# A change to a kernel

A Trainium2 kernel in Tile for eight cores. Each change is traced through the code before it is run; then its result is given, and at the end why.

## The inputs

From the reference program:

~~~python
kernel_name = 'mk_adj_preln_d4_adj_r2_681554'
~~~

The reference program's inputs, by name, type and shape, before any split over the cores:

~~~text
x: bfloat16 [4096, 128]
adj: bfloat16 [4096, 4096]
L0_gnn_kernel: bfloat16 [128, 128]
L0_gnn_bias: bfloat16 [128]
L0_gnn_beta: bfloat16 [4096]
L1_gnn_H_v: bfloat16 [128, 1]
L2_gnn_W: bfloat16 [128, 256]
L2_gnn_b: bfloat16 [128]
L3_gnn_Wq: bfloat16 [128, 128]
L3_gnn_bq: bfloat16 [128]
L3_gnn_Wk: bfloat16 [128, 128]
L3_gnn_bk: bfloat16 [128]
L3_gnn_Wv: bfloat16 [128, 128]
L3_gnn_bv: bfloat16 [128]
L3_gnn_Ws: bfloat16 [128, 128]
L3_gnn_bs: bfloat16 [128]
L3_gnn_Wb: bfloat16 [384, 1]
~~~

## The kernel

This version passes the check below. Lines that stand in the diff are not repeated here, as marked.

~~~python
import concourse.bass as bass
import concourse.tile as tile
from concourse import mybir
from concourse.bass_isa import ReduceOp
BF = mybir.dt.bfloat16
F32 = mybir.dt.float32
I32 = mybir.dt.int32
AF = mybir.ActivationFunctionType
OP = mybir.AluOpType
AX = mybir.AxisListType
PE, DVE, ACT = mybir.EngineType.PE, mybir.EngineType.DVE, mybir.EngineType.Activation
GROUPS = [list(range(8))]
BIG = 3.0e38
DLO, DHI = 1e-30, 1e34
SHARD = ("core_a", "core_b", "hbm")
def input_shard_spec():
    return {"x": (SHARD, None), "adj": (SHARD, None), "L0_gnn_beta": (SHARD,)}
def kernel(tc, ins, outs):
    nc = tc.nc
    ins = {k: v[tuple(slice(None) for _ in v.shape)] for k, v in ins.items()}
    out = outs[0][:, :] if not isinstance(outs[0], bass.AP) else outs[0]
    x, adj = ins["x"], ins["adj"]
    V, S, T, G = nc.vector, nc.scalar, nc.tensor, nc.gpsimd
    ds = bass.ds
    cms = []
    def pool(name, bufs=1):
# ... lines 27 to 33 stand in the diff
                      in_=x.rearrange("(b p i) f -> p b i f", b=2, i=2))
    def load(eng, name, shape, src):
        t = cp.tile(shape, BF, name=name)
        eng.dma_start(out=t[:], in_=src)
        return t
    S.preload_act_table_set("natural_log_exp_and_others")
    kern = load(nc.scalar, "kern", [128, 128], ins["L0_gnn_kernel"])
    adjv = adj.rearrange("(b p i) m -> p b i m", b=2, i=2)
    CH = [(0, c * 1024, 1024) for c in range(4)] + [(1, c * 1024, 1024) for c in range(3)] + [(1, 3072, 512), (1, 3584, 512)]
    adjn = [nat.tile([128, 2, w], BF, name=f"adjn{n}") for n, (_, _, w) in enumerate(CH)]
# ... lines 44 to 50 stand in the diff
                in_=ins["L0_gnn_beta"].rearrange("(b p i) -> p b i", b=2, i=2))
    bias_b = load(nc.gpsimd, "bias_b", [128, 128], ins["L0_gnn_bias"].unsqueeze(0).to_broadcast([128, 128]))
    hv_b = load(nc.gpsimd, "hv_b", [128, 128], ins["L1_gnn_H_v"].rearrange("f o -> o f").to_broadcast([128, 128]))
    ident = cp.tile([128, 128], BF, name="ident")
    V.memset(ident[:], 0.0)
    G.affine_select(out=ident[:], in_=ident[:], compare_op=OP.not_equal, fill=1.0, base=0,
                    pattern=[[-1, 128]], channel_multiplier=1)
    ident32 = cp.tile([128, 128], F32, name="ident32")
    V.tensor_copy(out=ident32[:], in_=ident[:])
    junk = cp.tile([128, 512], BF, name="junk")
    V.memset(junk[:], 0.0)
    eps_t = cp.tile([128, 1], F32, name="eps_t")
    V.memset(eps_t[:], 1e-5)
    pl0 = cp.tile([128, 4, 130], BF, name="pl0")
    all0 = nat.tile([128, 8, 4, 130], BF, name="all0")
    V.memset(pl0[:, :, 128:130], 1.0)
    pl1 = [cp.tile([128, 2, 132], BF, name=f"pl1{b}") for b in range(2)]
    for b in range(2):
        G.memset(pl1[b][:, :, 128:130], 1.0)
    ones32 = cp.tile([128, 32], BF, name="ones32")
    G.memset(ones32[:], 1.0)
    ones_row = cp.tile([1, 128], BF, name="ones_row")
    G.memset(ones_row[:], 1.0)
    adjT = bp.tile([128, 32, 512], BF, name="adjT")
    msk = bp.tile([128, 32, 512], BF, name="msk")
    all1 = [bp.tile([128, 8, 2, 132], BF, name=f"all1{b}") for b in range(2)]
    def stats(xs, js):
        st = wp.tile([128, len(js), 6], F32, name=f"st{len(js)}")
        mv = wp.tile([128, len(js), 2], F32, name=f"mv{len(js)}{js[0]}")
        for n, j in enumerate(js):
# ... lines 81 to 106 stand in the diff
            for i, (d, s) in enumerate(pairs):
                incs.append(cc.remote_dma_broadcast_einops(d, s, remote_sem=cc.sems[i], repeat=pat))
            for i, (d, s) in enumerate(pairs):
                cc.wait_inc(cc.sems[i], incs[i], acquire=[d])
    def unsafe(den, n, cnt, tag):
        cl = wp.tile([128, n], F32, name=f"cl{tag}")
# ... lines 113 to 118 stand in the diff
        flagi = wp.tile([1, 1], I32, name=f"flagi{tag}")
        V.tensor_copy(out=flagi[:], in_=flag[:])
        return flagi
    def If(flagi):
        return tc.If(nc.values_load(flagi[:], min_val=0, max_val=4096), preferred_fallthrough_block=False)
    x1 = cp.tile([128, 4, 128], F32, name="x1")
    x2 = cp.tile([128, 4, 128], F32, name="x2")
    x3 = cp.tile([128, 4, 128], F32, name="x3")
    pl2 = [cp.tile([128, 2, 128], BF, name=f"pl2{b}") for b in range(2)]
    base = cp.tile([128, 4, 128], F32, name="base")
    dgb = cp.tile([128, 4, 128], BF, name="dgb")
    order = [(r, j) for b in range(2) for r in range(8) for j in (2 * b, 2 * b + 1)]
    with tc.psum_pool(name="psa", bufs=1) as pa, tc.psum_pool(name="pst", bufs=4) as pt, \
            tc.manual_schedule(engines={PE, ACT}):
        def tq():
            return pt.tile([128, 4, 128], F32, name="tq")
        acc0 = [pa.tile([128, 2, 130], F32, name=f"acc0{b}") for b in range(2)]
        acc1 = [pa.tile([128, 2, 130], F32, name=f"acc1{b}") for b in range(2)]
        def dummy(n):
            for _ in range(n):
                jp = tq()
                T.matmul(jp[:].rearrange("p k n -> p (k n)"), lhsT=junk[:, 0:128], rhs=junk[:], start=True, stop=True)
        def zero(acc, stop=False):
            T.matmul(acc[:].rearrange("p i f -> p (i f)"), lhsT=junk[:, 0:128], rhs=junk[:, 0:260], start=not stop, stop=stop)
        a0 = all0[:].rearrange("p r j f -> p (r j) f")
        def trans(n, acts):
            b, c0, w = CH[n]
            nb, k0 = w // 256, c0 // 128
            src = adjn[n][:].rearrange("p i m -> p (i m)").bitcast(F32).rearrange("p (i m) -> p i m", i=2)
            for i in range(2):
                j = 2 * b + i
                t = tq()
                for k in range(nb):
                    T.transpose(t[:, k, :], src[:, i, k * 128:(k + 1) * 128], ident32[:])
                tb = t[:].rearrange("p k n -> p (k n)").bitcast(BF).rearrange("p (k n i) -> p k i n", n=128, i=2)
                dst = adjT[:, k0:k0 + 2 * nb, j * 128:(j + 1) * 128].rearrange("p (k i) n -> p k i n", i=2)
                (S.copy if acts[i] else V.tensor_copy)(out=dst, in_=tb[:, 0:nb])
        dummy(8)
        h0 = wp.tile([128, 4, 128], BF, name="h")
# ... lines 158 to 173 stand in the diff
        G.tensor_tensor(out=dgb[:], in0=ident[:].unsqueeze(1).to_broadcast([128, 4, 128]),
                        in1=beta[:].unsqueeze(2).to_broadcast([128, 4, 128]), op=OP.mult)
        G.tensor_tensor(out=base[:], in0=xb[:], in1=bias_b[:].unsqueeze(1).to_broadcast([128, 4, 128]), op=OP.add)
        def mm0(n):
            b, c0, w = CH[n]
            for i in range(2):
                j = 2 * b + i
                for kt in range(c0 // 128, (c0 + w) // 128):
                    T.matmul(acc0[b][:, i, 0:129], lhsT=adjT[:, kt, j * 128:(j + 1) * 128], rhs=a0[:, kt, 0:129],
                             start=False, stop=False)
        def fin0(b):
            for i in range(2):
                j = 2 * b + i
                T.matmul(acc0[b][:, i, 0:129], lhsT=dgb[:, j, :], rhs=pl0[:, j, 0:129], start=False, stop=(i == 1))
            rd = wp.tile([128, 2], F32, name=f"rd0{b}")
            V.reciprocal(out=rd[:], in_=acc0[b][:, :, 128])
            for i in range(2):
                V.scalar_tensor_tensor(out=x1[:, 2 * b + i, :], in0=acc0[b][:, i, 0:128], scalar=rd[:, i:i + 1],
                                       in1=base[:, 2 * b + i, :], op0=OP.mult, op1=OP.add)
            return stats(x1[:], (2 * b, 2 * b + 1))
        def post0(b, mv):
            yield from norm_steps(x1[:], [pl1[b][:, i, 0:128] for i in range(2)], (2 * b, 2 * b + 1), mv)
            for i in range(2):
                sc = wp.tile([128, 128], F32, name=f"sc{i}")
# ... lines 198 to 204 stand in the diff
        for n in range(4):
            mm0(n)
        mv = fin0(0)
        trans(4, (1, 0))
        for _ in post0(0, mv):
            pass
        trans(5, (1, 1))
        mm0(4)
        trans(6, (1, 0))
        mm0(5)
        trans(7, (1, 0))
        mm0(6)
        trans(8, (1, 0))
# ... lines 218 to 225 stand in the diff
        w2, wk, wq, wv, ws = lc[:, 0:2, :].rearrange("p a f -> p (a f)"), lc[:, 2, :], lc[:, 3, :], lc[:, 4, :], lc[:, 5, :]
        wb_b = lc[:, 6:9, :].rearrange("p a f -> p (a f)")
        b2, bv, bs = lc[0:1, 9, :], lc[:, 10, :], lc[:, 11, :]
        bq, wbp = lc[:, 12, 0:1], lc[:, 13, 0:2]
        def late_constants():
            V.tensor_copy(out=lc[0:1, :, 0:1], in_=pl1[1][0:1, 0, 0:14].unsqueeze(2))
            for dst, src in ((w2, ins["L2_gnn_W"]), (wk, ins["L3_gnn_Wk"]), (wq, ins["L3_gnn_Wq"]), (wv, ins["L3_gnn_Wv"]),
                             (ws, ins["L3_gnn_Ws"]), (wb_b, ins["L3_gnn_Wb"].rearrange("f o -> o f").to_broadcast([128, 384])),
                             (b2, ins["L2_gnn_b"].unsqueeze(0)), (bv, ins["L3_gnn_bv"].unsqueeze(0).to_broadcast([128, 128])),
                             (bs, ins["L3_gnn_bs"].unsqueeze(0).to_broadcast([128, 128])), (bq, ins["L3_gnn_bq"].unsqueeze(1))):
                nc.sync.dma_start(out=dst, in_=src)
            wbv = ins["L3_gnn_Wb"].rearrange("(g c h) o -> h c (g o)", g=3, h=4)
            for h in range(4):
                for g in range(2):
                    nc.sync.dma_start(out=wbp[32 * h:32 * h + 32, g:g + 1], in_=wbv[h, :, 2 * g:2 * g + 1])
        w2T = cp.tile([128, 2, 128], BF, name="w2T")
        def mm1(e, src, last=False):
            for j in range(4):
                T.matmul(acc1[j // 2][:, j % 2, 0:129], lhsT=e[:, j * 128:(j + 1) * 128], rhs=src[:, 0:129],
                         start=False, stop=last and j % 2 == 1)
        def unit1(n):
            r, jj = order[n]
            kt = 4 * r + jj
            src = all1[jj // 2][:, r, jj % 2, :]
            e = w1.tile([128, 512], BF, name="e")
            S.activation(out=e[:], in_=adjT[:, kt, :], func=AF.Exp, scale=src.bitcast(F32)[:, 65:66])
            V.tensor_tensor(out=e[:], in0=e[:], in1=msk[:, kt, :], op=OP.min)
            mm1(e, src, n == 31)
        chain = post0(1, mv)
        for n in range(32):
            unit1(n)
            if n in (5, 6, 7):
                next(chain, None)
            if n == 8:
                late_constants()
            if n == 26:
                tp2 = tq()
                tp2b = tp2[:, 0, :].bitcast(BF).rearrange("p (i f) -> p i f", i=2)
                for i in range(2):
                    T.transpose(tp2b[:, i, :], w2[:, i * 128:(i + 1) * 128], ident[:])
                V.tensor_copy(out=w2T[:], in_=tp2b)
        dn1 = wp.tile([128, 4], F32, name="dn1")
        rd1 = wp.tile([128, 4], F32, name="rd1")
        def den1():
            for b in range(2):
                V.reciprocal(out=rd1[:, 2 * b:2 * b + 2], in_=acc1[b][:, :, 128])
        def out1(b):
            for i in range(2):
# ... lines 274 to 288 stand in the diff
                M = fp.tile([128, 512], F32, name="M")
                V.memset(R[:], -BIG)
                def logit(r, j):
                    mn = fp.tile([128, 512], F32, name="mn")
                    a = adjT[:, ds(r * 4 + j, 1), :].rearrange("p k n -> p (k n)")
                    src = all1[j // 2][:, ds(r, 1), j % 2, :].rearrange("p r f -> p (r f)")
                    V.tensor_scalar(out=mn[:], in0=a, scalar1=0.0, scalar2=-1e30, op0=OP.is_equal, op1=OP.mult)
                    V.scalar_tensor_tensor(out=mn[:], in0=a, scalar=src.bitcast(F32)[:, 65:66], in1=mn[:],
                                           op0=OP.mult, op1=OP.add)
                    return mn, src
                with tc.For_i(0, 8, 1) as r:
                    for j in range(4):
                        mn, _ = logit(r, j)
                        V.tensor_max(out=R[:], in0=R[:], in1=mn[:])
                G.partition_all_reduce(M[:], R[:], 128, ReduceOp.max)
                for b in range(2):
                    zero(acc1[b])
                with tc.For_i(0, 8, 1) as r:
                    for j in range(4):
                        mn, src = logit(r, j)
                        V.tensor_sub(out=mn[:], in0=mn[:], in1=M[:])
                        e = fp.tile([128, 512], BF, name="ef")
                        S.activation(out=e[:], in_=mn[:], func=AF.Exp)
                        mm1(e, src)
# ... lines 313 to 328 stand in the diff
                  in_=ident[:].rearrange("p (h c) -> p h c", h=4))
    wAp = cp.tile([128, 1], F32, name="wAp")
    G.tensor_tensor(out=wAp[:], in0=wbp[:, 0:1], in1=wbp[:, 1:2], op=OP.add)
    sel = cp.tile([128, 4], F32, name="sel")
    G.tensor_copy(out=sel[:], in_=ident[:].rearrange("p (h c) -> p h c", h=4)[:, :, 0])
    selb = cp.tile([128, 4], F32, name="selb")
    V.tensor_reduce(out=selb[:], in_=ident[:].rearrange("p (h c) -> p h c", h=4), axis=AX.X, op=OP.add)
    G.tensor_tensor(out=perm[:, 128:132], in0=selb[:], in1=wAp[:].to_broadcast([128, 4]), op=OP.mult)
    bqf = cp.tile([128, 1], F32, name="bqf")
    G.tensor_copy(out=bqf[:], in_=bq)
    wB = cp.tile([128, 128], F32, name="wB")
    G.tensor_tensor(out=wB[:], in0=wb_b[:, 128:256], in1=wb_b[:, 256:384], op=OP.subtract)
    plk = [cp.tile([128, 256], BF, name=f"plk{b}") for b in range(2)]
    plv = [cp.tile([128, 2, 128], BF, name=f"plv{b}") for b in range(2)]
    pl4 = [cp.tile([128, 2, 128], BF, name=f"pl4{b}") for b in range(2)]
    allk = [late.tile([128, 8, 256], BF, name=f"allk{b}") for b in range(2)]
    allv = [late.tile([128, 8, 2, 128], BF, name=f"allv{b}") for b in range(2)]
    all4 = [late.tile([128, 8, 2, 128], BF, name=f"all4{b}") for b in range(2)]
    qT = cp.tile([128, 512], BF, name="qT")
    xr = cp.tile([128, 4, 128], F32, name="xr")
    nz0 = cp.tile([128, 4], F32, name="nz0")
    sm = 1.0 / (32.0 ** 0.5)
    ov = out.rearrange("(r b p i) f -> b p r i f", r=8, b=2, i=2)
    with tc.psum_pool(name="psb", bufs=1) as pa, tc.psum_pool(name="pss", bufs=1) as ps, \
            tc.tile_pool(name="w3", bufs=10) as w3, tc.manual_schedule(engines={PE, ACT}):
        ring, turn = ["s0", "s1", "s2"], 0
        def slot():
            nonlocal turn
            turn += 1
            return ps.tile([128, 2, 512], F32, name=ring[turn % len(ring)])
# ... lines 359 to 365 stand in the diff
                for i in range(2):
# ... lines 367 to 377 stand in the diff
            S.copy(out=aggT[:, 2 * b:2 * b + 2, :].rearrange("p j f -> p (j f)"), in_=agg[b][:, 0:256])
        def ypre(b):
            y = slot()
            for i in range(2):
                T.matmul(y[:, i, 0:128], lhsT=ones_row[:], rhs=b2, start=True, stop=False)
                T.matmul(y[:, i, 0:128], lhsT=h2T[:, 2 * b + i, :], rhs=w2T[:, 0, :], start=False, stop=False)
            return y
        h3 = [wp.tile([128, 2, 128], BF, name=f"h3{b}") for b in range(2)]
        def post2(b, y):
            js = slice(2 * b, 2 * b + 2)
            for i in range(2):
# ... lines 389 to 398 stand in the diff
        def vproj(b):
            vp = bank(1)[:, 0:256].rearrange("p (i f) -> p i f", i=2)
            for i in range(2):
                T.matmul(vp[:, i, :], lhsT=h3T[b][:, i, :], rhs=wv, start=True, stop=True)
            V.tensor_tensor(out=plv[b][:], in0=vp, in1=bv.unsqueeze(1).to_broadcast([128, 2, 128]), op=OP.add)
            gather([(allk[b][:], plk[b][:]), (allv[b][:].rearrange("p r j f -> p r (j f)"), plv[b][:].rearrange("p j f -> p (j f)"))],
                   "R p f -> S p R f")
        def qproj(b):
            qp = slot()[:, 0, 0:256]
            T.matmul(qp, lhsT=wq, rhs=h3T[b][:].rearrange("p j f -> p (j f)"), start=True, stop=True)
            V.tensor_scalar(out=qT[:, 256 * b:256 * b + 256], in0=qp, scalar1=bqf[:], scalar2=None, op0=OP.add)
        def rproj(b):
            js = slice(2 * b, 2 * b + 2)
            rp = slot()[:, 0, 0:256].rearrange("p (i f) -> p i f", i=2)
            for i in range(2):
                T.matmul(rp[:, i, :], lhsT=h3T[b][:, i, :], rhs=ws, start=True, stop=True)
            V.tensor_tensor(out=xr[:, js, :], in0=rp, in1=bs.unsqueeze(1).to_broadcast([128, 2, 128]), op=OP.add)
            for i in range(2):
# ... lines 417 to 429 stand in the diff
        mm2(1, 1, range(2, 8))
# ... lines 431 to 446 stand in the diff
        def zero3(nd, n, stop=False):
            for a in nd:
                T.matmul(a[:, 0:n], lhsT=junk[:, 0:128], rhs=junk[:, 0:n], start=not stop, stop=stop)
        kts = [4 * r + j for r, j in order]
        NP = 6
        pairs = [(kts[2 * n], kts[2 * n + 1]) for n in range(NP)]
        units = [(p, 0) for p in pairs] + [(kt, None) for kt in kts[2 * NP:]] + [(p, 1) for p in pairs]
        es = {}
        def kof(kt, h):
            j = kt % 4
            return allk[j // 2][32 * h:32 * h + 32, kt // 4, (j % 2) * 128:(j % 2) * 128 + 128]
        def raw(what, b, hp):
            s = slot()
            for n, kt in enumerate([what] if b is None else what):
                cols = slice(0, 512) if b is None else half(b)
                w = cols.stop - cols.start
                for i in range(2):
                    h = 2 * hp + i
                    T.matmul(s[:, i, n * w:n * w + w], lhsT=kof(kt, h), rhs=qT[32 * h:32 * h + 32, cols],
                             start=True, stop=True)
            return s
        def half(b):
            return slice(256 * b, 256 * b + 256)
        def scores(u):
            what, b = units[u]
            for hp in range(2):
                s = raw(what, b, hp)
                e = w3.tile([128, 2, 512], BF, name="e3")
                S.activation(out=e[:], in_=s[:], func=AF.Exp, scale=sm)
                m = msk[:, what, :] if b is None else msk[:, what[0]:what[0] + 2, half(b)]
# ... lines 477 to 541 stand in the diff
                M = fp.tile([128, 4, 256], F32, name="M")
                Rf, Mf = (a[:].rearrange("p h n -> p (h n)") for a in (R, M))
                V.memset(R[:], -BIG)
                def dyn(r, j):
                    ss = [slot(), slot()]
                    k = fp.tile([128, 1, 128], BF, name="kc")
                    V.tensor_copy(out=k[:], in_=allk[j // 2][:, ds(r, 1), (j % 2) * 128:(j % 2) * 128 + 128])
                    for h in range(4):
                        T.matmul(ss[h // 2][:, h % 2, 0:256], lhsT=k[32 * h:32 * h + 32, 0, :],
                                 rhs=qT[32 * h:32 * h + 32, half(b)], start=True, stop=True)
                    return [s[:, :, 0:256] for s in ss]
                def kt_of(t, r, j):
                    return t[:, ds(r * 4 + j, 1), half(b)].rearrange("p k n -> p (k n)")
                with tc.For_i(0, 8, 1) as r:
                    for j in range(4):
                        s = dyn(r, j)
                        mn = fp.tile([128, 256], F32, name="mn")
                        V.tensor_scalar(out=mn[:], in0=kt_of(adjT, r, j), scalar1=0.0, scalar2=-BIG,
                                        op0=OP.is_equal, op1=OP.mult)
                        l = fp.tile([128, 4, 256], F32, name="l")
                        for hp in range(2):
                            V.scalar_tensor_tensor(out=l[:, 2 * hp:2 * hp + 2, :], in0=s[hp], scalar=sm,
                                                   in1=mn[:].unsqueeze(1).to_broadcast([128, 2, 256]), op0=OP.mult, op1=OP.add)
                        V.tensor_max(out=R[:], in0=R[:], in1=l[:])
                G.partition_all_reduce(Mf, Rf, 128, ReduceOp.max)
                nd = accumulators(256, [bank(0), bank(1)])
                with tc.For_i(0, 8, 1) as r:
                    for j in range(4):
                        s = dyn(r, j)
                        l = fp.tile([128, 4, 256], F32, name="l")
                        for hp in range(2):
                            h2 = slice(2 * hp, 2 * hp + 2)
                            V.scalar_tensor_tensor(out=l[:, h2, :], in0=s[hp], scalar=sm, in1=M[:, h2, :],
                                                   op0=OP.mult, op1=OP.subtract)
                        e = fp.tile([128, 4, 256], BF, name="ef")
                        S.activation(out=e[:], in_=l[:], func=AF.Exp)
                        V.tensor_tensor(out=e[:], in0=e[:], in1=kt_of(msk, r, j).unsqueeze(1).to_broadcast([128, 4, 256]),
                                        op=OP.min)
                        v = fp.tile([128, 1, 128], BF, name="vc")
                        V.tensor_copy(out=v[:], in_=allv[j // 2][:, ds(r, 1), j % 2, :])
                        av1(nd, slice(0, 256), v[:, 0, :], lambda h: e[:, h, :])
                zero3(nd, 256, stop=True)
                V.tensor_copy(out=flat(oT[b]), in_=nd[0][:, 0:256])
                V.tensor_copy(out=flat(dT[b]), in_=nd[1][:, 0:256])
            tail(b, safe=True)
        def store(b):
            gather([(all4[b][:], pl4[b][:])], "R p j f -> S p R j f")
            for q in range(2):
                (nc.sync, nc.scalar)[q].dma_start(out=ov[b, :, 4 * q:4 * q + 4], in_=all4[b][:, 4 * q:4 * q + 4])
        U = len(units)
# ... lines 592 to 627 stand in the diff
~~~

## The check

Each version is built for the chip and then run in the instruction-level simulator with its race detector on. The run must end, and the outputs must be finite and agree with the reference within bounds. A version can fail by a data race, a semaphore race, a deadlock, NaN or inf, wrong values, a read of memory that it has not written, or a refusal by the build. The simulator fills memory that was never written with NaN and refuses most reads of bytes that still belong to an earlier tile. Tile gives a tile its slot at its first write; tiles of one tag take their slots in the order in which the code first writes them, while other ready work may be reordered; a deadlock over slots is found when the kernel is built.

## Change 1, to the kernel above

~~~diff
--- before.py
+++ after.py
@@ -27,7 +27,7 @@
         cm = tc.tile_pool(name=name, bufs=bufs)
         cms.append(cm)
         return cm.__enter__()
-    cp, bp, wp, w1 = pool("const"), pool("big"), pool("work"), pool("w1", 4)
+    cp, bp, wp, w1 = pool("const"), pool("big"), pool("work"), pool("w1", 8)
     nat = pool("nat")
     xb = cp.tile([128, 4, 128], BF, name="xb")
     nc.sync.dma_start(out=xb[:].rearrange("p (b i) f -> p b i f", i=2),
@@ -44,7 +44,7 @@
     def load_adj(n):
         b, c0, w = CH[n]
         nc.sync.dma_start(out=adjn[n][:], in_=adjv[:, b, :, c0:c0 + w])
-    for n in range(4):
+    for n in range(3):
         load_adj(n)
     beta = cp.tile([128, 4], BF, name="beta")
     nc.gpsimd.dma_start(out=beta[:].rearrange("p (b i) -> p b i", i=2),
@@ -81,26 +81,37 @@
             V.bn_stats(out=st[:, n, :], in_=xs[:, j, :])
             V.bn_aggr(out=mv[:, n, :], in_=st[:, n, :])
         return mv
-    def norm_steps(xs, houts, js, mv):
+    def rstd_of(js, mv):
         k = f"{len(js)}{js[0]}"
         lnv = wp.tile([128, len(js)], F32, name="lnv" + k)
         S.activation(out=lnv[:], in_=mv[:, :, 1], func=AF.Ln, bias=eps_t[:])
         yield
         rstd = wp.tile([128, len(js)], F32, name="rstd" + k)
         S.activation(out=rstd[:], in_=lnv[:], func=AF.Exp, scale=-0.5)
-        yield
+        return rstd
+    def apply_norm(xs, houts, js, mv, rstd, relu=True):
+        k = f"{len(js)}{js[0]}"
         nb = wp.tile([128, len(js)], F32, name="nb" + k)
         V.scalar_tensor_tensor(out=nb[:], in0=mv[:, :, 0], scalar=-1.0, in1=rstd[:], op0=OP.mult, op1=OP.mult)
         for n, j in enumerate(js):
             if n % 2 == 0:
                 V.tensor_scalar(out=houts[n], in0=xs[:, j, :], scalar1=rstd[:, n:n + 1],
                                 scalar2=nb[:, n:n + 1], op0=OP.mult, op1=OP.add)
-                V.tensor_scalar(out=houts[n], in0=houts[n], scalar1=0.0, scalar2=None, op0=OP.max)
+                if relu:
+                    V.tensor_scalar(out=houts[n], in0=houts[n], scalar1=0.0, scalar2=None, op0=OP.max)
             else:
-                S.activation(out=houts[n], in_=xs[:, j, :], func=AF.Relu, bias=nb[:, n:n + 1], scale=rstd[:, n:n + 1])
-    def norm(xs, houts, js):
-        for _ in norm_steps(xs, houts, js, stats(xs, js)):
-            pass
+                S.activation(out=houts[n], in_=xs[:, j, :], func=AF.Relu if relu else AF.Identity,
+                             bias=nb[:, n:n + 1], scale=rstd[:, n:n + 1])
+    def norm_steps(xs, houts, js, mv, relu=True):
+        rstd = yield from rstd_of(js, mv)
+        yield
+        apply_norm(xs, houts, js, mv, rstd, relu)
+    def run(steps):
+        while True:
+            try:
+                next(steps)
+            except StopIteration as e:
+                return e.value
     def gather(pairs, pat):
         with tc.collective(replica_groups=GROUPS, shared_outs=[d for d, _ in pairs], sems=len(pairs)) as cc:
             incs = []
@@ -113,6 +124,7 @@
         V.tensor_scalar(out=cl[:], in0=den, scalar1=DLO, scalar2=DHI, op0=OP.max, op1=OP.min)
         bad = wp.tile([128, n], BF, name=f"bad{tag}")
         V.tensor_tensor(out=bad[:], in0=cl[:], in1=den, op=OP.not_equal)
+        yield
         T.matmul(cnt, lhsT=ones32[:, 0:1], rhs=bad[:], start=True, stop=True)
         flag = wp.tile([1, 1], F32, name=f"flag{tag}")
         V.tensor_reduce(out=flag[:], in_=cnt, axis=AX.X, op=OP.add)
@@ -158,16 +170,17 @@
         tp = tq()
         tpb = tp[:, 0:2, :].rearrange("p k n -> p (k n)").bitcast(BF).rearrange("p (j n) -> p j n", j=4)
         hT = wp.tile([128, 4, 128], BF, name="hT")
-        norm(xb[:], [h0[:, j, :] for j in range(4)], range(4))
+        run(norm_steps(xb[:], [h0[:, j, :] for j in range(4)], range(4), stats(xb[:], range(4)), False))
         for j in range(4):
             T.transpose(tpb[:, j, :], h0[:, j, :], ident[:])
-        S.copy(out=hT[:], in_=tpb)
-        trans(0, (1, 0))
+        S.activation(out=hT[:, 0:2, :], in_=tpb[:, 0:2, :], func=AF.Relu)
+        V.tensor_scalar(out=hT[:, 2:4, :], in0=tpb[:, 2:4, :], scalar1=0.0, scalar2=None, op0=OP.max)
         g0p = tq()
         for j in range(4):
             T.matmul(g0p[:, j, :], lhsT=hT[:, j, :], rhs=kern[:], start=True, stop=True)
-        V.tensor_copy(out=pl0[:, :, 0:128], in_=g0p[:])
-        for n in range(4, len(CH)):
+        V.tensor_copy(out=pl0[:, 2:4, 0:128], in_=g0p[:, 2:4, :])
+        S.copy(out=pl0[:, 0:2, 0:128], in_=g0p[:, 0:2, :])
+        for n in range(3, len(CH)):
             V.tensor_copy(out=adjn[n][0:1, 0, 0:1], in_=pl0[0:1, 3, 127:128])
             load_adj(n)
         gather([(all0[:], pl0[:])], "R p j f -> S p R j f")
@@ -198,7 +211,7 @@
                 V.scalar_tensor_tensor(out=sc[:], in0=pl1[b][:, i, 0:128], scalar=1.0, in1=hv_b[:], op0=OP.mult,
                                        op1=OP.mult, accum_out=pl1[b][:].bitcast(F32)[:, i, 65:66])
             gather([(all1[b][:].bitcast(I32), pl1[b][:].bitcast(I32))], "R p j f -> S p R j f")
-        for n in range(1, 4):
+        for n in range(4):
             trans(n, (1, 0))
         for a in acc0 + acc1:
             zero(a)
@@ -218,8 +231,8 @@
         mm0(7)
         mm0(8)
         mv = fin0(1)
-        for c in range(8):
-            ks = slice(4 * c, 4 * c + 4)
+        for c in range(16):
+            ks = slice(2 * c, 2 * c + 2)
             V.tensor_scalar(out=msk[:, ks, :], in0=adjT[:, ks, :], scalar1=0.0, scalar2=BIG,
                             op0=OP.not_equal, op1=OP.mult)
         lc = cp.tile([128, 14, 128], BF, name="lc")
@@ -274,15 +287,18 @@
                 j = 2 * b + i
                 V.scalar_tensor_tensor(out=x2[:, j, :], in0=acc1[b][:, i, 0:128], scalar=rd1[:, j:j + 1],
                                        in1=x1[:, j, :], op0=OP.mult, op1=OP.add)
-            norm(x2[:], [pl2[b][:, i, :] for i in range(2)], (2 * b, 2 * b + 1))
+            mv = stats(x2[:], (2 * b, 2 * b + 1))
+            return mv, run(rstd_of((2 * b, 2 * b + 1), mv))
+        def fin1(b, mv, rstd):
+            apply_norm(x2[:], [pl2[b][:, i, :] for i in range(2)], (2 * b, 2 * b + 1), mv, rstd)
         den1()
         cnt = tq()
         for b in range(2):
             V.tensor_copy(out=dn1[:, 2 * b:2 * b + 2], in_=acc1[b][:, :, 128])
         dummy(2)
-        flag1 = unsafe(dn1[:], 4, cnt[0:1, 0, 0:4], "1")
-        dummy(3)
-        out1(0)
+        flag1 = run(unsafe(dn1[:], 4, cnt[0:1, 0, 0:4], "1"))
+        dummy(2)
+        mv, rstd = out1(0)
         with If(flag1):
             with tc.tile_pool(name="fb1", bufs=1) as fp:
                 R = fp.tile([128, 512], F32, name="R")
@@ -313,16 +329,22 @@
                 for b in range(2):
                     zero(acc1[b], stop=True)
             den1()
-            out1(0)
-        dummy(6)
-        all2 = [None, None]
-        late = None
+            mv2, rstd2 = out1(0)
+            V.tensor_copy(out=mv[:], in_=mv2[:])
+            V.tensor_copy(out=rstd[:], in_=rstd2[:])
+        fin1(0, mv, rstd)
+        dummy(4)
+        h2T = cp.tile([128, 4, 128], BF, name="h2T")
+        tp2 = tq()[:, 0, :].bitcast(BF)
+        for i in range(2):
+            T.transpose(tp2[:, i * 128:(i + 1) * 128], pl2[0][:, i, :], ident[:])
+        S.copy(out=h2T[:, 0:2, :].rearrange("p j f -> p (j f)"), in_=tp2)
         nat_cm = cms.pop()
         nat_cm.__exit__(None, None, None)
         late = pool("late")
         all2 = [late.tile([128, 8, 2, 128], BF, name=f"all2{b}") for b in range(2)]
         gather([(all2[0][:], pl2[0][:])], "R p j f -> S p R j f")
-        out1(1)
+        fin1(1, *out1(1))
         gather([(all2[1][:], pl2[1][:])], "R p j f -> S p R j f")
     perm = cp.tile([128, 132], BF, name="perm")
     G.tensor_copy(out=perm[:, 0:128].rearrange("p (c h) -> p h c", h=4),
@@ -359,7 +381,6 @@
         def bank(n):
             return pa.tile([128, 512], F32, name=("num", "dn")[n])
         agg = [bank(b) for b in range(2)]
-        h2T = wp.tile([128, 4, 128], BF, name="h2T")
         aggT = wp.tile([128, 4, 128], BF, name="aggT")
         def mm2(pb, b, rs):
             for r in rs:
@@ -367,11 +388,14 @@
                     T.matmul(agg[b][:, 0:256], lhsT=all2[pb][:, r, i, :],
                              rhs=adjT[:, 4 * r + 2 * pb + i, 256 * b:256 * b + 256],
                              start=(pb == 0 and r == 0 and i == 0), stop=(pb == 1 and r == 7 and i == 1))
-        def transposed(dst, srcs):
+        def transposed(dst, srcs, relu=False):
             t = slot()[:, 0, 0:128].bitcast(BF)
             for i in range(2):
                 T.transpose(t[:, i * 128:(i + 1) * 128], srcs[i], ident[:])
-            V.tensor_copy(out=dst, in_=t)
+            if relu:
+                V.tensor_scalar(out=dst, in0=t, scalar1=0.0, scalar2=None, op0=OP.max)
+            else:
+                V.tensor_copy(out=dst, in_=t)
         def tr2(b):
             transposed(h2T[:, 2 * b:2 * b + 2, :].rearrange("p j f -> p (j f)"), [pl2[b][:, i, :] for i in range(2)])
         def aggcopy(b):
@@ -389,10 +413,10 @@
                 T.matmul(y[:, i, 0:128], lhsT=aggT[:, 2 * b + i, :], rhs=w2T[:, 1, :], start=False, stop=True)
             V.scalar_tensor_tensor(out=x3[:, js, :], in0=y[:, :, 0:128], scalar=0.0, in1=x2[:, js, :], op0=OP.max, op1=OP.add)
             j2 = (2 * b, 2 * b + 1)
-            return norm_steps(x3[:], [h3[b][:, i, :] for i in range(2)], j2, stats(x3[:], j2))
+            return norm_steps(x3[:], [h3[b][:, i, :] for i in range(2)], j2, stats(x3[:], j2), False)
         h3T = [wp.tile([128, 2, 128], BF, name=f"h3T{b}") for b in range(2)]
         def kproj(b):
-            transposed(h3T[b][:].rearrange("p j f -> p (j f)"), [h3[b][:, i, :] for i in range(2)])
+            transposed(h3T[b][:].rearrange("p j f -> p (j f)"), [h3[b][:, i, :] for i in range(2)], True)
             kp = bank(0)[:, 0:256]
             T.matmul(kp, lhsT=wk, rhs=h3T[b][:].rearrange("p j f -> p (j f)"), start=True, stop=True)
             V.tensor_copy(out=plk[b][:], in_=kp)
@@ -417,13 +441,13 @@
                 zt = wp.tile([128, 128], F32, name="zt")
                 V.scalar_tensor_tensor(out=zt[:], in0=xr[:, 2 * b + i, :], scalar=-1.0, in1=wB[:], op0=OP.mult,
                                        op1=OP.mult, accum_out=nz0[:, 2 * b + i:2 * b + i + 1])
-        tr2(0)
+        y0 = ypre(0)
         mm2(0, 0, range(8))
-        y0 = ypre(0)
         mm2(0, 1, range(8))
         tr2(1)
-        mm2(1, 0, range(8))
+        mm2(1, 0, range(4))
         y1 = ypre(1)
+        mm2(1, 0, range(4, 8))
         aggcopy(0)
         mm2(1, 1, range(2))
         steps = post2(0, y0)
@@ -431,16 +455,17 @@
         next(steps)
         next(steps)
         aggcopy(1)
-        next(steps, None)
+        run(steps)
         steps = post2(1, y1)
         kproj(0)
         vproj(0)
         qproj(0)
-        for _ in steps:
-            pass
+        run(steps)
         kproj(1)
         vproj(1)
         qproj(1)
+        rproj(0)
+        rproj(1)
         def accumulators(n, nd):
             zero3(nd, n)
             return nd
@@ -477,65 +502,75 @@
                 ev = e[:] if b is None else e[:].rearrange("p i (k n) -> p i k n", k=2)
                 V.tensor_tensor(out=ev, in0=ev, in1=m.unsqueeze(1).to_broadcast([128, 2] + list(m.shape[1:])), op=OP.min)
                 es[u, hp] = e
-        def av1(nd, cols, vw, eh):
+        def av1(nd, cols, vw, eh, last=False):
             for a in range(2):
                 for h in range(4):
                     hs = slice(32 * h, 32 * h + 32)
-                    T.matmul(nd[a][hs, cols], lhsT=vw[:, hs] if a == 0 else ones32[:], rhs=eh(h), start=False, stop=False)
+                    T.matmul(nd[a][hs, cols], lhsT=vw[:, hs] if a == 0 else ones32[:], rhs=eh(h),
+                             start=False, stop=last)
         def vof(kt):
             return allv[kt % 4 // 2][:, kt // 4, kt % 2, :]
         def av(u, nd, cols=None):
             what, b = units[u]
             if b is None:
-                av1(nd, slice(0, 512), vof(what), lambda h: es[u, h // 2][:, h % 2, :])
+                av1(nd, slice(0, 512), vof(what), lambda h: es[u, h // 2][:, h % 2, :], u == F)
             else:
                 for n in range(2):
-                    av1(nd, cols, vof(what[n]), lambda h: es[u, h // 2][:, h % 2, half(n)])
+                    av1(nd, cols, vof(what[n]), lambda h: es[u, h // 2][:, h % 2, half(n)], u == U - 1 and n == 1)
         oT = [wp.tile([128, 2, 128], BF, name=f"oT{b}") for b in range(2)]
         dT = [wp.tile([128, 2, 128], F32, name=f"dT{b}") for b in range(2)]
-        dn3 = [wp.tile([128, 2, 4], F32, name=f"dn3{b}") for b in range(2)]
         part = [wp.tile([128, 256], F32, name=f"part{a}") for a in range(2)]
         def flat(t):
             return t[:].rearrange("p j f -> p (j f)")
-        def tail(b, safe=False):
+        tmp = {}
+        def tail(b, safe=False, between=None):
             js = slice(2 * b, 2 * b + 2)
-            d8 = bank(1)
-            dnat = d8[:, 0:8].rearrange("p (i h) -> p i h", i=2)
+            dt = bank(1)
+            d8 = dt[:].rearrange("p (i h c) -> p i h c", i=4, h=4)[:, 0:2, :, 0]
             o = bank(0)[:, 0:264].rearrange("p (i f) -> p i f", i=2)
             for i in range(2):
-                T.matmul(dnat[:, i, :], lhsT=dT[b][:, i, :], rhs=sel[:], start=True, stop=True)
+                T.transpose(dt[:, i * 128:(i + 1) * 128], dT[b][:, i, :], ident32[:])
             for i in range(2):
                 T.matmul(o[:, i, :], lhsT=oT[b][:, i, :], rhs=perm[:], start=True, stop=True)
             rd = wp.tile([128, 2, 4], F32, name=f"rd{b}")
             if safe:
-                V.tensor_scalar(out=dn3[b][:], in0=dnat, scalar1=1e-30, scalar2=None, op0=OP.max)
-                V.reciprocal(out=rd[:], in_=dn3[b][:])
+                V.tensor_scalar(out=rd[:], in0=d8, scalar1=1e-30, scalar2=None, op0=OP.max)
+                V.reciprocal(out=rd[:], in_=rd[:])
             else:
-                V.reciprocal(out=rd[:], in_=dnat)
+                V.reciprocal(out=rd[:], in_=d8)
+                dn3 = wp.tile([128, 2, 4], F32, name=f"dn3{b}")
+                V.tensor_copy(out=dn3[:], in_=d8)
+                check = unsafe(dn3[:].rearrange("p i h -> p (i h)"), 8, dt[0:1, 256:264], f"3{b}")
+                next(check)
             zh = wp.tile([128, 2, 4], F32, name=f"zh{b}")
             z = wp.tile([128, 2], F32, name=f"z{b}")
-            bt = wp.tile([128, 2], F32, name=f"bt{b}")
+            if not safe:
+                tmp[b] = (wp.tile([128, 2], F32, name=f"bt{b}"), wp.tile([128, 2, 128], F32, name=f"d{b}"),
+                          wp.tile([128, 2, 128], F32, name=f"t4{b}"))
+            bt, d, t = tmp[b]
             for i in range(2):
                 V.scalar_tensor_tensor(out=zh[:, i, :], in0=o[:, i, 128:132], scalar=1.0, in1=rd[:, i, :], op0=OP.mult,
                                        op1=OP.mult, accum_out=z[:, i:i + 1])
             for i in range(2):
                 S.activation(out=bt[:, i:i + 1], in_=z[:, i:i + 1], func=AF.Exp, scale=-1.0,
                              bias=nz0[:, 2 * b + i:2 * b + i + 1])
-            flag = None if safe else unsafe(d8[:, 0:8], 8, d8[0:1, 16:24], f"3{b}")
             u = wp.tile([128, 2, 128], F32, name=f"u{b}")
             V.tensor_tensor(out=u[:].rearrange("p j (c h) -> p j c h", h=4),
                             in0=o[:, :, 0:128].rearrange("p j (c h) -> p j c h", h=4),
                             in1=rd[:].unsqueeze(2).to_broadcast([128, 2, 32, 4]), op=OP.mult)
-            d = wp.tile([128, 2, 128], F32, name=f"d{b}")
-            t = wp.tile([128, 2, 128], F32, name=f"t4{b}")
-            (G if b == 0 else V).tensor_tensor(out=d[:], in0=xr[:, js, :], in1=u[:], op=OP.subtract)
+            if between is not None:
+                between()
+            flag = None if safe else run(check)
+            G.tensor_tensor(out=d[:], in0=xr[:, js, :], in1=u[:], op=OP.subtract)
+            V.tensor_add(out=t[:], in0=x3[:, js, :], in1=u[:])
+            return flag
+        def tail_end(b):
+            bt, d, t = tmp[b]
             V.tensor_scalar(out=bt[:], in0=bt[:], scalar1=1e38, scalar2=1.0, op0=OP.min, op1=OP.add)
             V.reciprocal(out=bt[:], in_=bt[:])
-            V.tensor_add(out=t[:], in0=x3[:, js, :], in1=u[:])
             for i in range(2):
                 V.scalar_tensor_tensor(out=pl4[b][:, i, :], in0=d[:, i, :], scalar=bt[:, i:i + 1], in1=t[:, i, :],
                                        op0=OP.mult, op1=OP.add)
-            return flag
         def again(b):
             with tc.tile_pool(name=f"fb3{b}", bufs=1) as fp:
                 R = fp.tile([128, 4, 256], F32, name="R")
@@ -592,36 +627,40 @@
         F = U - 1 - NP
         scores(0)
         scores(1)
-        rproj(0)
-        rproj(1)
         nd = accumulators(512, [bank(0), bank(1)])
         for u in range(2, F + 3):
             scores(u)
             av(u - 2, nd, slice(0, 256) if u - 2 < NP else None)
-        zero3(nd, 512, stop=True)
         V.tensor_copy(out=flat(dT[0]), in_=nd[1][:, half(0)])
         V.tensor_copy(out=flat(oT[0]), in_=nd[0][:, half(0)])
         for a in range(2):
             V.tensor_copy(out=part[a][:], in_=nd[a][:, half(1)])
+        scores(F + 3)
         s2 = slot()
         ring.remove(ring[turn % 3])
         nd = accumulators(256, [s2[:, a, :] for a in range(2)])
-        for u in range(F + 3, U):
+        av(F + 1, nd, slice(0, 256))
+        for u in range(F + 4, U - 2):
             scores(u)
             av(u - 2, nd, slice(0, 256))
-            if u == U - 2:
-                flag0 = tail(0)
+        scores(U - 2)
+        def rest():
+            scores(U - 1)
+            av(U - 4, nd, slice(0, 256))
+        flag0 = tail(0, between=rest)
+        av(U - 3, nd, slice(0, 256))
         with If(flag0):
             again(0)
+        tail_end(0)
         av(U - 2, nd, slice(0, 256))
         av(U - 1, nd, slice(0, 256))
-        zero3(nd, 256, stop=True)
         V.tensor_add(out=flat(dT[1]), in0=part[1][:], in1=nd[1][:, 0:256])
         V.tensor_add(out=flat(oT[1]), in0=part[0][:], in1=nd[0][:, 0:256])
         flag1 = tail(1)
-        store(0)
         with If(flag1):
             again(1)
+        tail_end(1)
+        store(0)
         store(1)
     for cm in reversed(cms):
         cm.__exit__(None, None, None)
~~~

### Trace

1. Hunks in the diff's order.
   - `w1` goes from 4 to 8 bufs; tag `e` is 1024 B per partition.
   - Adj chunks loaded at the start go from 4 to 3.
   - `norm_steps` is split into `rstd_of` and `apply_norm`; `run` is added and `norm` removed.
   - `unsafe` becomes a generator with a `yield` before its matmul.
   - h0 is left without relu, which moves to the copies into `hT`; the pl0 copy is split; `trans(0)` moves after the gather.
   - The `msk` loop goes from 8 pieces to 16.
   - `out1` returns `(mv, rstd)`, and `fin1` applies the norm. The fallback copies `mv2`, `rstd2` into `mv`, `rstd`.
   - `h2T` moves to `cp`, and its first half is transposed in a `tq` tile.
   - `transposed` gains relu; `ypre`/`mm2` and `rproj` are reordered.
   - `av1` gains `last`; `tail` is split with `tail_end`, using `tmp`, `between` and a transposed `dt`.
   - The final loop is reordered.

2. Space. `w1` grows by 4 × 1024 = 4096 B and `h2T` (1024 B) only changes pool. Among the large printed tiles are `bp` = 32768 + 32768 + 8448 = 73984 B and `nat` = 7×4096 + 2×2048 + 8320 = 41088 B. Against roughly 208 KiB usable, the growth is small.

3. Adj loads. The second loop now runs n = 3..8. Each pass first writes `adjn[n][0:1, 0, 0:1]` from `pl0[0:1, 3, 127:128]`, which `V.tensor_copy(out=pl0[:, 2:4, 0:128], ...)` has written. `load_adj(n)` then overwrites that element. `trans(n)` for n = 0..3 comes after all of these in code, so every chunk has a writer before its transpose.

4. Relu after the transpose. `h0` holds the normalised value, and `hT` takes max(.,0) on both halves: ScalarE Relu on j 0..1, VectorE max on j 2..3. Transposing commutes with relu. Reading bf16 from PSUM is legal, since the Trainium skill allows any dtype on reads. `AF.Identity` is among the cheap filler functions of every table set, so the function itself raises no table problem.

5. Generators. Does `chain` still finish in three `next` calls? First: Ln, yield. Second: Exp, return into `norm_steps`, yield. Third: `apply_norm`, the `sc` loop, the gather, end. `n in (5, 6, 7)` gives exactly three. `run(unsafe(...))` returns `flagi` through `e.value`. In `tail`, `next(check)` stops before the matmul and `run(check)` finishes it.

6. `out1` around the If. Outside:
   `mv, rstd = out1(0)`, then `with If(flag1):` ... `mv2, rstd2 = out1(0)`, `V.tensor_copy(out=mv[:], in_=mv2[:])`, and after the block `fin1(0, mv, rstd)`.
   Which slots do these take? `stats` does `mv = wp.tile([128, len(js), 2], F32, name=f"mv{len(js)}{js[0]}")`. With js = (0, 1) both calls give the name `mv20`. `rstd_of` names its tile `"rstd" + k`, with k = "20" in both calls.

7. The pool is `wp = pool("work")` with `def pool(name, bufs=1)`, so tag `mv20` has one slot and so has `rstd20`. The sequence is:
   - (a) `stats` writes `mv`, which takes the only `mv20` slot.
   - (b) In the If, `V.bn_aggr(out=mv[:, n, :], ...)` is the first write of `mv2` and needs that slot.
   - (c) The slot is free only when every accessor of `mv` has run. These include the copy into `mv` inside the If and the `apply_norm` reads in `fin1`.
   - (d) That copy reads `mv2`, so it comes after (b).
   Thus (b) waits for (d) and (d) waits for (b).

8. Could some line break the cycle? A distinct name would, but neither `stats` nor `rstd_of` takes a suffix. A second buffer would, but only `w1` was raised. An early release of `mv` would, but `fin1(0, mv, rstd)` stands after the block. Skipping the fallback at run time does not help, because slots are assigned while the kernel is built and the If body is scheduled anyway. The old code ran the whole norm inside `out1`, so the first `mv20` had its last access before the second was first written. The cycle is therefore new, and `rstd20` has the same one.

9. `tail`/`again` for comparison. `tail_end` needs `bt`, `d`, `t` after `again(b)`. The line `if not safe: tmp[b] = (...)` makes those tiles once, and the safe call rewrites the same objects. `rd`, `zh`, `z` and `u` from the first call have no accessor after that call, so their one-slot tags turn over. `dn3` is made only when not safe. No such cycle arises there.

10. PSUM slots at the second layer. The order is `y0` on s1, `tr2(1)` on s2, `y1` on s0, and the transpose in `kproj(0)` on s1 again. `post2(0, y0)`, the last user of `y0`, is issued before that. `h2T[:, 0:2]` is written by the new `S.copy` before `ypre(0)`.

11. Last loop. U = 6 + 20 + 6 = 32 and F = 25. The first accumulation ends at av(25), which has `u == F`. Then come scores(28), av(26), scores(29) with av(27), scores(30), `rest` with scores(31) and av(28), and then av(29), av(30), av(31). Every unit appears once. At most four units, eight `e3` tiles, are outstanding against 10 bufs. In `tail`, `dt` columns 0:256 hold the transposes and 256:264 the count, so they are disjoint. Each column of a 32-wide head block is the same sum, so taking `c` = 0 gives the denominator.

12. Forecast. The layout, ordering and numeric changes traced hold up. The one certain fault is the one-slot tags `mv20` and `rstd20`: two tiles of each must be alive at once around `with If(flag1)`. It does not depend on the schedule or data, and it should appear as a slot deadlock when the kernel is built, before any simulated value exists.

Verdict before the run: it deadlocks (chance of passing: 4 in 100).

### Result

The version deadlocked.

~~~text
concourse.bass_interp.DeadlockException: Deadlock detected!
Tile mv20_951 (needed by I-953, InstBNStatsAggregate from kernel.py::82) is waiting for a slot of tag 'mv20' (without tag= or offset=, a tile's tag is its name) of pool 'work' (bufs=1); all of that tag's slots are held by mv20_830.
If the tiles on a line above must be live at the same time, raise bufs= for their tag or give some of them another tag.
Core 0, ins I-957, InstActivation from kernel.py::87 deadlocked waiting for instruction I-953, InstBNStatsAggregate from kernel.py::82 to complete in instruction I-957
Core 0, ins I-957, InstActivation from kernel.py::87 deadlocked waiting for instruction I-955, InstBNStatsAggregate from kernel.py::82 to complete in instruction I-957
Core 0, ins I-959, InstActivation from kernel.py::90 deadlocked waiting for instruction I-957, InstActivation from kernel.py::87 to complete in instruction I-959
Core 0, ins I-960, InstTensorCopy from kernel.py::333 deadlocked waiting for instruction I-953, InstBNStatsAggregate from kernel.py::82 to complete in instruction I-960
Core 0, ins I-960, InstTensorCopy from kernel.py::333 deadlocked waiting for instruction I-955, InstBNStatsAggregate from kernel.py::82 to complete in instruction I-960
Core 0, ins I-961, InstTensorCopy from kernel.py::334 deadlocked waiting for instruction I-959, InstActivation from kernel.py::90 to complete in instruction I-961
Core 0, ins I-2732, BassTileRelease from test.py::544 deadlocked waiting for instruction I-953, InstBNStatsAggregate from kernel.py::82 to complete in instruction I-2732
Core 0, ins I-2732, BassTileRelease from test.py::544 deadlocked waiting for instruction I-955, InstBNStatsAggregate from kernel.py::82 to complete in instruction I-2732
Core 0, ins I-2733, BassTileRelease from test.py::544 deadlocked waiting for instruction I-960, InstTensorCopy from kernel.py::333 to complete in instruction I-2733
Core 0, ins I-2733, BassTileRelease from concourse/kernels
~~~

## Trying a fix

Step 7 found this: `mv20_951`, first written by I-953 for `mv2` in the If, waits for the slot that `mv20_830` holds until `fin1`. `rstd20` has the same slip. A repair must give the fallback's `mv2` and `rstd2` their own tags.

~~~diff
--- before.py
+++ after.py
@@ -75,13 +75,13 @@
     msk = bp.tile([128, 32, 512], BF, name="msk")
     all1 = [bp.tile([128, 8, 2, 132], BF, name=f"all1{b}") for b in range(2)]
-    def stats(xs, js):
+    def stats(xs, js, tag=""):
         st = wp.tile([128, len(js), 6], F32, name=f"st{len(js)}")
-        mv = wp.tile([128, len(js), 2], F32, name=f"mv{len(js)}{js[0]}")
+        mv = wp.tile([128, len(js), 2], F32, name=f"mv{len(js)}{js[0]}{tag}")
         for n, j in enumerate(js):
             V.bn_stats(out=st[:, n, :], in_=xs[:, j, :])
             V.bn_aggr(out=mv[:, n, :], in_=st[:, n, :])
         return mv
-    def rstd_of(js, mv):
-        k = f"{len(js)}{js[0]}"
+    def rstd_of(js, mv, tag=""):
+        k = f"{len(js)}{js[0]}{tag}"
         lnv = wp.tile([128, len(js)], F32, name="lnv" + k)
         S.activation(out=lnv[:], in_=mv[:, :, 1], func=AF.Ln, bias=eps_t[:])
@@ -283,11 +283,11 @@
             for b in range(2):
                 V.reciprocal(out=rd1[:, 2 * b:2 * b + 2], in_=acc1[b][:, :, 128])
-        def out1(b):
+        def out1(b, tag=""):
             for i in range(2):
                 j = 2 * b + i
                 V.scalar_tensor_tensor(out=x2[:, j, :], in0=acc1[b][:, i, 0:128], scalar=rd1[:, j:j + 1],
                                        in1=x1[:, j, :], op0=OP.mult, op1=OP.add)
-            mv = stats(x2[:], (2 * b, 2 * b + 1))
-            return mv, run(rstd_of((2 * b, 2 * b + 1), mv))
+            mv = stats(x2[:], (2 * b, 2 * b + 1), tag)
+            return mv, run(rstd_of((2 * b, 2 * b + 1), mv, tag))
         def fin1(b, mv, rstd):
             apply_norm(x2[:], [pl2[b][:, i, :] for i in range(2)], (2 * b, 2 * b + 1), mv, rstd)
@@ -330,5 +330,5 @@
                     zero(acc1[b], stop=True)
             den1()
-            mv2, rstd2 = out1(0)
+            mv2, rstd2 = out1(0, "fb")
             V.tensor_copy(out=mv[:], in_=mv2[:])
             V.tensor_copy(out=rstd[:], in_=rstd2[:])
~~~

`mv20fb`, `lnv20fb` and `rstd20fb` take their own slots, so the two copies in the If can run while `mv20` and `rstd20` stay live for `fin1`. The new tiles hold 16, 8 and 8 B per partition before padding, which is little. `tail` already keeps its live tiles in `tmp`. The remaining risk is a fault in the reordered last loop or in PSUM use, hidden until now by the build's deadlock; the printed code shows none. Chance of passing: 87 in 100.

The patched version passed the check.

The run confirms that separate `fb` tags for `mv` and `rstd` remove the build deadlock, and that no second fault stopped the check; the patched version was not run on a chip. The patch cures the fault and keeps every part of the change. It gives up a little space for three small tiles. `lnv20` needed no second tag, since its last reader, the `Exp`, comes before the block. Separate tags are not the only repair, as the "must" before the patch has it: passing the first `mv` and `rstd` into the fallback, to be written there directly, would be another place to mend.

## Why change 1 failed

The deciding rule, that tiles of one tag share its `bufs` slots and a tile's name is its tag, comes from the message and the code. Before the change `out1` ran the whole norm, so the first `mv20` and `rstd20` had their last access before the fallback's tiles of those names were first written.

On a chip. The build stops while the instructions are being ordered, so no program exists and nothing reaches a chip.

The trace in hindsight. The forecast was right. Steps 6 to 8 decided it and hold: same names, one slot, and reads of the first tile after the block.

The message confirms the `mv20` cycle. It does not name `rstd20` as waiting for a slot, because the `Exp` that would first write it is already stopped behind the `Ln`. That second cycle follows from the code and was not run by itself; the patched version removes both.

Step 2 forms no full space total, but the patched version, which needs slightly more space, was built. It also leaves the orders of steps 10 and 11 as they were, which supports both in the simulator.

To carry over. When a helper is split so that its tiles are read after a conditional block that calls the helper again, check whether its tile names repeat in a pool with `bufs=1`; a copy from the second tile back into the first then closes a cycle over the slot. The rule itself is wider: for any tag of an SBUF or PSUM pool, with or without a conditional block, no more tiles can be live at once than the tag has `bufs`.
